# A change to a kernel

A Trainium2 kernel in raw Bass. Each change is traced through the code before it is run; then its result is given, and at the end why.

## The inputs

From the reference program:

~~~python
kernel_name = 'mk_conv_preact_d4_conv_nchw256_r4_1f32fe'
~~~

The reference program's inputs, by name, type and shape:

~~~text
x: float32 [16, 64, 16, 16]
L0_conv_pre_w: float32 [64, 64]
L0_conv_pre_b: float32 [64]
L0_conv_pre_gn_g: float32 [64]
L0_conv_pre_gn_b: float32 [64]
L0_conv_sp_w1: float32 [64, 16]
L0_conv_sp_b1: float32 [16]
L0_conv_sp_w2: float32 [16, 16]
L0_conv_sp_b2: float32 [16]
L0_conv_alpha_w: float32 [16, 24]
L0_conv_alpha_b: float32 [24]
L0_conv_mu_w: float32 [16, 24]
L0_conv_mu_b: float32 [24]
L0_conv_sigma_w: float32 [16, 24]
L0_conv_sigma_b: float32 [24]
L0_conv_mix_w: float32 [16, 24]
L0_conv_mix_b: float32 [24]
L0_conv_gate_w: float32 [16, 4]
L0_conv_gate_b: float32 [4]
L0_conv_post_w: float32 [64, 64]
L0_conv_post_b: float32 [64]
L0_conv_post_gn_g: float32 [64]
L0_conv_post_gn_b: float32 [64]
L1_conv_W_in: float32 [296, 64]
L1_conv_conv_w: float32 [160, 1, 3, 3]
L1_conv_conv_b: float32 [160]
L1_conv_dt_bias: float32 [8]
L1_conv_A_log: float32 [8]
L1_conv_D: float32 [8]
L1_conv_ln_g: float32 [128]
L1_conv_ln_b: float32 [128]
L1_conv_W_out: float32 [64, 128]
L2_conv_Wq: float32 [64, 64]
L2_conv_bq: float32 [64]
L2_conv_Wk: float32 [64, 64]
L2_conv_bk: float32 [64]
L2_conv_Wv: float32 [64, 64]
L2_conv_bv: float32 [64]
L2_conv_Wo: float32 [64, 64]
L2_conv_bo: float32 [64]
L3_conv_weight: float32 [64, 64, 3, 3]
L3_conv_bias: float32 [64]
L3_conv_off_w: float32 [18, 64, 3, 3]
L3_conv_off_b: float32 [18]
L3_conv_mask_w: float32 [9, 64, 3, 3]
L3_conv_mask_b: float32 [9]
~~~

## The kernel

This version passes the check below. Parts that the changes do not touch are left out, as marked.

~~~python
from contextlib import ExitStack
import numpy as np
import concourse.bass as bass
from concourse import mybir
F32 = mybir.dt.float32
BF16 = mybir.dt.bfloat16
ALU = mybir.AluOpType
ACT = mybir.ActivationFunctionType
AX = mybir.AxisListType
B, C, H, W = 16, 64, 16, 16
N = H * W
P = 128
NP = B // 2
# ... lines 14 to 17 left out
HP, WP = H + 2, W + 2
W3 = 3
NH2, HD2 = 8, 8
NQ = B // 4
def ds(start, size):
    return bass.ds(start, size)
class Memory:
    semaphores = None
    def __init__(self, nc, name):
        self.nc, self.name, self.ctx = nc, name, ExitStack()
# ... lines 28 to 32 left out
    def sb(self, name, shape, dt=F32):
        return self.ctx.enter_context(self.nc.sbuf_tensor(f"{self.name}_{name}", shape, dt))
    def ps(self, name, shape, dt=F32):
        return self.ctx.enter_context(self.nc.psum_tensor(f"{self.name}_{name}", shape, dt))
    def sem(self, name):
        return Memory.semaphores.enter_context(self.nc.semaphore(f"{self.name}_{name}"))
    def sems(self, names):
        return [self.sem(n) for n in names.split()]
class Steps:
    def __init__(self, eng, sem, n=0):
        self.eng, self.sem, self.n = eng, sem, n
    def __call__(self, ins):
        ins.then_inc(self.sem, 1)
        self.n += 1
        self.eng.wait_ge(self.sem, self.n)
    def free(self, ins):
        ins.then_inc(self.sem, 1)
        self.n += 1
    def settle(self):
        self.eng.wait_ge(self.sem, self.n)
class NormSignals:
    def __init__(self, mem):
        self.own, self.stats_ready, self.mean_ready, self.sp_ready, self.spread_ready, self.var_ready, self.sd_ready = (
            mem.sems("norm_own norm_stats norm_mean norm_sp norm_spread norm_var norm_sd"))
        self.norms = self.own_steps = 0
class GroupNorm:
# ... lines 59 to 61 left out
        self.turn = signals.norms
        self.avg, self.mean, self.spread = avg, mean, spread
        self.bn, self.mv = mem.sb(name + "_bn", [P, NP, 6]), mem.sb(name + "_mv", [P, NP, 2])
        self.d, self.sp, self.var, self.sd, self.scale, self.shift = (
            mem.sb(f"{name}_{n}", [P, NP]) for n in ("d", "sp", "var", "sd", "scale", "shift"))
    def vector(self, dve, source, bias=None, gamma=None, beta=None):
        on, turn = self.signals, self.turn
# ... lines 69 to 77 left out
        dve.sem_inc(on.stats_ready, 1)
        dve.wait_ge(on.mean_ready, turn)
# ... lines 80 to 82 left out
        dve.wait_ge(on.spread_ready, turn)
        dve.tensor_scalar(self.sp[:], self.spread, EPS, None, ALU.add).then_inc(on.var_ready, 1)
        dve.wait_ge(on.sd_ready, turn)
# ... lines 86 to 96 left out
    def tensor(self, pe):
        on, turn = self.signals, self.turn
        pe.wait_ge(on.stats_ready, turn)
        pe.matmul(self.mean, self.avg[:], self.mv[:, :, 0], start=True, stop=True).then_inc(on.mean_ready, 1)
        pe.wait_ge(on.sp_ready, turn)
        pe.matmul(self.spread, self.avg[:], self.var[:], start=True, stop=True).then_inc(on.spread_ready, 1)
    def scalar(self, act):
        on, turn = self.signals, self.turn
        act.wait_ge(on.var_ready, turn)
        act.activation(self.sd[:], self.sp[:], ACT.Sqrt).then_inc(on.sd_ready, 1)
def layer0(nc, ins, signals, x, x_in, avg2):
    with Memory(nc, "L0") as m:
# ... lines 109 to 124 left out
        (loaded, own, xn_ready, y1_ready, norm1_ready, z_ready, s1_ready, h1_ready, s2_ready, h2_ready, sel_ready,
         par_ready, exp_in, exp_out, coef_ready) = m.sems(
            "loaded own xn_ready y1_ready norm1_ready z_ready s1_ready h1_ready s2_ready h2_ready sel_ready "
            "par_ready exp_in exp_out coef_ready")
        (uu_ready, e_ready, poly_ready, t_ready, t_used, norm2_ready, out_ready, added) = m.sems(
# ... lines 130 to 133 left out
        with nc.Block() as block:
            @block.sync
            def _(sp):
                for dst, src in LOADS:
                    sp.dma_start(dst, ins[src]).then_inc(loaded, 16)
            @block.vector
            def _(dve):
# ... lines 141 to 154 left out
                dve.sem_inc(norm1_ready, 1)
# ... lines 156 to 162 left out
                per_basis = lambda v: v[:, :].unsqueeze(2).broadcast_to([P, NP, NB])
# ... lines 164 to 167 left out
                dve.sem_inc(exp_in, 1)
# ... lines 169 to 180 left out
                dve.sem_inc(coef_ready, 1)
# ... lines 182 to 186 left out
                dve.sem_inc(t_ready, 2)
                with dve.Fori(0, NP // 2) as i:
                    for q in range(2):
                        k = 2 * i + q
                        dve.wait_ge(t_ready, k + 1)
                        for j in range(NB):
                            dve.tensor_scalar(poly[:, q, j, :], z[:, ds(k, 1), :], zc1[:, ds(k, 1), j], zc0[:, ds(k, 1), j],
# ... lines 194 to 202 left out
                dve.sem_inc(norm2_ready, 1)
# ... lines 204 to 208 left out
            def _(pe):
# ... lines 210 to 223 left out
                pe.sem_inc(t_used, 2)
                pe.wait_ge(coef_ready, 1)
                with pe.Fori(0, NP // 2) as i:
                    for q in range(2):
                        k = 2 * i + q
                        pe.matmul(y2[:, ds(k, 1), :], w_post[:], z[:, ds(k, 1), :], start=True, stop=False)
                        pe.wait_ge(t_ready, k + 3)
                        for j in range(NB):
                            mm = pe.matmul(y2[:, ds(k, 1), :], w_post[:], t[:, q, j:j + 1, :], start=False, stop=(j == NB - 1))
# ... lines 233 to 235 left out
            def _(act):
# ... lines 237 to 254 left out
                with act.Fori(0, NP // 2) as i:
                    for q in range(2):
                        k = 2 * i + q
                        act.wait_ge(t_ready, k + 1)
                        for j in range(NB):
                            act.activation(uu[:, q, j, :], z[:, ds(k, 1), :], ACT.Square, scale=inv[:, ds(k, 1), j],
                                           bias=minus_mu[:, ds(k, 1), j]).then_inc(uu_ready, 1)
# ... lines 262 to 268 left out
def pad_stack(nc, pool, edge_ready, xpad, stack):
    pool.memset(xpad[:], 0.0).then_inc(edge_ready, 1)
    pool.wait_ge(edge_ready, 1)
    pool.memset(stack[C:P, :, H * WP + WP:HP * WP], 0.0).then_inc(edge_ready, 1)
def send_stack(sp, xpad_ready, stack_in, xpad, stack):
    for g in range(NQ):
        sp.wait_ge(xpad_ready, 2 * g + 2)
        src = xpad[:, 2 * g:2 * g + 2, :]
        dst = stack[:, 4 * g:4 * g + 4, :].rearrange("p (n e) s -> p n e s", e=2)
        for e in range(2):
            sp.dma_start(dst[0:C, :, e, :], src[C * e:C * e + C]).then_inc(stack_in[g], 16)
            sp.dma_start(dst[C:P, :, e, 0:(HP - 1) * WP], src[C * e:C * e + C, :, WP:HP * WP]).then_inc(stack_in[g], 16)
def image(stack, b, n=1):
    return stack[:, ds(b, n), :].rearrange("p n (r c) -> p n r c", c=WP)
# ... lines 283 to 285 left out
def layer1(nc, ins, signals, x, avg2):
    with Memory(nc, "L1") as m:
        w_in, cw = m.sb("w_in", [P, DI + 32]), m.sb("cw", [P, 6, DI + 32])
        w_tap = m.sb("w_tap", [P, 6, DI + 32])
        w_z, w_dt, w_out, w_out2, w_cen = m.sb("w_z", [P, DI]), m.sb("w_dt", [P, 32]), m.sb("w_out", [P, C]), m.sb("w_out2", [P, P]), m.sb("w_cen", [P, C])
        w_g = m.sb("w_g", [P, C])
        ident, center, ones = m.sb("ident", [P, P]), m.sb("center", [P, P]), m.sb("ones", [P, C])
        quarter, vec = m.sb("quarter", [P, 4]), m.sb("vec", [P, 7])
        a_exp, b_out = m.sb("a_exp", [P, 1]), m.sb("b_out", [P, 1])
        xpad, stack = m.sb("xpad", [P, NP, HP * WP]), m.sb("stack", [P, B, HP * WP])
        dt, dt_e, da = m.sb("dt", [P, NQ, N]), m.sb("dt_e", [P, NQ, N]), m.sb("da", [P, NQ, N])
        xs, zs, bc = m.sb("xs", [P, 4, N]), m.sb("zs", [P, 4, N]), m.sb("bc", [P, NQ, N])
        b_t, bt_all, da_t, v = m.sb("b_t", [P, 2, 4, 32]), m.sb("bt_all", [P, NQ, 2, 4, DS1]), m.sb("da_t", [P, NQ, 2, 4, NH1]), m.sb("v", [P, 2, 4, DI])
# ... lines 299 to 305 left out
        (loaded, weights_in, own, edge_ready, xpad_ready, tap_ready, g_ready, cen_ps, cen_ready, dt_ps, dt_v, dt_exp, dt_ln, act_own, da_tps, bc_conv, bc_ready) = m.sems(
            "loaded weights_in own edge_ready xpad_ready tap_ready g_ready cen_ps cen_ready dt_ps dt_v dt_exp dt_ln act_own da_tps bc_conv bc_ready")
        stack_in = m.sems("stack_in0 stack_in1 stack_in2 stack_in3")
        (conv_ready, acts_ready, bt_ready, xt_ready, bt_copied, v_ready, kv_ps, kv_ready, y_ps, y_own, y_ready, cen_y, sq_ready, o_ready,
         var_ready, o_copied) = m.sems(
            "conv_ready acts_ready bt_ready xt_ready bt_copied v_ready kv_ps kv_ready y_ps y_own y_ready cen_y sq_ready o_ready var_ready o_copied")
        added, sd_ready, sd_in = m.sems("added sd_ready sd_in")
        LOADS = [(w_in[:], "w_in"), (w_z[:], "w_z"), (w_dt[:], "w_dt"), (w_out[:], "w_out"), (w_out2[:], "w_out2"),
                 (ident[:], "ident"), (center[:], "center"), (ones[:], "ones"), (quarter[:], "quarter"), (vec[:], "l1_vec")]
        LOADS += [(cw[C * e:C * e + C, 3 * k:3 * k + 3, :], ins["conv_w"][2 * k + e:2 * k + e + 1].broadcast_to([C, 3, DI + 32]))
                  for k, e in ((0, 0), (0, 1), (1, 0))]
        with nc.Block() as block:
            @block.sync
            def _(sp):
                for dst, src in LOADS:
                    sp.dma_start(dst, ins[src] if isinstance(src, str) else src).then_inc(loaded, 16)
# ... lines 322 to 324 left out
            def _(pool):
                pad_stack(nc, pool, edge_ready, xpad, stack)
                pool.wait_ge(edge_ready, 2)
                pool.memset(cw[C:P, 3:6, :], 0.0).then_inc(edge_ready, 1)
# ... lines 329 to 331 left out
            def _(dve):
                gn.vector(dve, lambda p: x[:, p, :])
                dve.wait_ge(edge_ready, 4)
                for p in range(NP):
                    dst = xpad[:, p, :].rearrange("p (r c) -> p r c", c=WP)[:, 1:1 + H, 1:1 + W]
                    dve.tensor_scalar(dst, x[:, p, :].rearrange("p (r c) -> p r c", c=W), gn.scale[:, p:p + 1], gn.shift[:, p:p + 1],
                                      ALU.mult, ALU.add).then_inc(xpad_ready, 1)
                dve.wait_ge(loaded, 16 * len(LOADS))
                dve.tensor_tensor(w_tap[:], cw[:], w_in[:, :].unsqueeze(1).broadcast_to([P, 6, DI + 32]), ALU.mult).then_inc(tap_ready, 1)
                dve.tensor_scalar(w_g[:], w_out[:], vec[:, 3:4], None, ALU.mult).then_inc(g_ready, 1)
                dve.wait_ge(cen_ps, 2)
                dve.tensor_copy(w_cen[:], k_ps[:, 0, 0:C]).then_inc(cen_ready, 1)
                dve.tensor_copy(b_out[:], k_ps[:, 0, C:C + 1]).then_inc(cen_ready, 1)
# ... lines 345 to 348 left out
                dve.sem_inc(dt_v, 1)
# ... lines 350 to 352 left out
                dve.sem_inc(dt_v, 1)
# ... lines 354 to 358 left out
                dve.sem_inc(y_ready, 2)
                dve.sem_inc(o_copied, 2)
                with dve.Fori(0, NQ) as q:
                    dve.tensor_copy(b_t[:, :, :, DS1:2 * DS1].rearrange("p h j k -> p (h j) k"),
                                    bt_all[:, ds(q, 1)].rearrange("p q h j k -> p (q h j) k")).then_inc(bt_copied, 1)
                    dve.wait_ge(xt_ready, q + 1)
                    for h in range(2):
                        dve.tensor_tensor(v[:, h].rearrange("p j (h d) -> p (j h) d", d=HD1),
                                          t_ps[:, h].rearrange("p j (h d) -> p (j h) d", d=HD1),
                                          da_t[:, ds(q, 1), h].rearrange("p q j h -> p (q j h)").unsqueeze(2).broadcast_to([P, 4 * NH1, HD1]),
                                          ALU.mult).then_inc(v_ready, 1)
                    dve.wait_ge(kv_ps, q + 1)
                    dve.tensor_tensor(kv[:], k_ps[:, 0, 0:DI].unsqueeze(1).broadcast_to([P, 4, DI]),
                                      quarter[:, :].unsqueeze(2).broadcast_to([P, 4, DI]), ALU.mult).then_inc(kv_ready, 1)
# ... lines 373 to 382 left out
                    dve.tensor_copy(o_all[:, ds(2 * q, 2), :], k_ps[:]).then_inc(o_copied, 1)
                    dve.wait_ge(var_ready, q + 1)
                    dve.tensor_copy(var_all[:, ds(2 * q, 2), :], t_y[:, 0:2, :]).then_inc(o_copied, 1)
                dve.wait_ge(o_copied, 2 * NQ + 2)
                for h in range(2):
                    r = slice(4 * h, 4 * h + 4)
                    step(dve.tensor_scalar(var_all[:, r, :], var_all[:, r, :], EPS, None, ALU.add))
                    dve.sem_inc(sd_in, 1)
                for h in range(2):
                    r = slice(4 * h, 4 * h + 4)
# ... lines 393 to 397 left out
            def _(act):
# ... lines 399 to 408 left out
                with act.Fori(0, NQ) as q:
# ... lines 410 to 415 left out
                for h in range(2):
                    r = slice(4 * h, 4 * h + 4)
# ... lines 418 to 420 left out
            def _(pe):
# ... lines 422 to 424 left out
                pe.matmul(k_ps[:, 0, 0:C], center[:], w_g[:], start=True, stop=True).then_inc(cen_ps, 1)
                pe.matmul(k_ps[:, 0, C:C + 1], w_out2[:], vec[:, 4:5], start=True, stop=True).then_inc(cen_ps, 1)
                for g in range(NQ):
# ... lines 428 to 449 left out
                def quad(q, more):
                    pe.wait_ge(o_copied, 2 * q + 2)
                    pe.wait_ge(acts_ready, 2 * q + 1)
                    for h in range(2):
                        for j in range(4):
                            mm = pe.transpose(t_ps[:, h, j, :], xs[:, j, h * P:(h + 1) * P], ident[:])
# ... lines 456 to 467 left out
                    for j in range(4):
                        mm = pe.matmul(t_y[:, j, :], kv[:, j, :], bc[:, ds(q, 1), :], start=True, stop=True)
# ... lines 470 to 477 left out
                    for j in range(4):
                        mm = pe.matmul(k_ps[C * (j % 2):C * (j % 2) + C, j // 2, :], w_cen[:], y[:, j, :], start=True, stop=True)
                    mm.then_inc(o_ready, 1)
                    pe.wait_ge(sq_ready, q + 1)
                    for j in range(4):
                        mm = pe.matmul(t_y[C * (j % 2):C * (j % 2) + C, j // 2, :], ones[:], sq[:, j, :], start=True, stop=True)
                    mm.then_inc(var_ready, 1)
                for g in range(NQ):
# ... lines 486 to 490 left out
                for g in range(NQ):
                    for h in range(2):
                        mm = pe.transpose(t_ps[:, g // 2, 2 * (g % 2) + h, :], da[:, g, h * P:(h + 1) * P], ident[:])
                mm.then_inc(da_tps, 1)
                pe.wait_ge(bc_ready, 1)
                for g in range(NQ):
                    for h in range(2):
                        mm = pe.transpose(z_ps[:, g, h * P:(h + 1) * P], bc[:, g, h * P:(h + 1) * P], ident[:])
                mm.then_inc(bt_ready, 1)
                pe.wait_ge(y_ready, 2)
                proj_z(0)
                with pe.Fori(0, NQ - 1) as q:
                    quad(q, True)
                quad(NQ - 1, False)
def layer2(nc, ins, signals, x, avg2):
    TOP = 48
    with Memory(nc, "L2") as m:
        w_q, w_k, w_v, ident = (m.sb(n, [P, P]) for n in ("w_q", "w_k", "w_v", "ident"))
        w_o, b_v, vec = m.sb("w_o", [P, 2, C]), m.sb("b_v", [P, P]), m.sb("vec", [P, 3])
# ... lines 510 to 516 stand in the diff
        ctx, ctx_r, ctx_n, ctx_c = m.sb("ctx", [P, 2, 2, N]), m.sb("ctx_r", [P, 16]), m.sb("ctx_n", [P, 2, 2, 4 * HD2]), m.sb("ctx_c", [P, P])
# ... lines 518 to 524 stand in the diff
        stacked = m.sems("stacked0 stacked1 stacked2 stacked3")
        (max_ps, max_read, mx_turned, m_ready, m_stacked, s_ready, e_ready, ev_done, ctx_ready, ctx_turned, ctx_normed, ctx_back,
         ctx_copied, o_ready, o_added, v_x_ready, norm_own, passed) = m.sems(
            "max_ps max_read mx_turned m_ready m_stacked s_ready e_ready ev_done ctx_ready ctx_turned ctx_normed ctx_back "
            "ctx_copied o_ready o_added v_x_ready norm_own passed")
        LOADS = [(t[:], n) for t, n in ((w_q, "w_q"), (w_k, "w_k"), (w_v, "w_v"), (ident, "ident"), (w_o, "w_o"), (b_v, "b_v"), (vec, "l2_vec"))]
        with nc.Block() as block:
            @block.sync
            def _(sp):
# ... lines 534 to 579 stand in the diff
                        n = 2 * i + b
                        pool.wait_ge(ev_done, 2 * n + 2)
                        pool.tensor_copy(v_x[:, b, :, :, 0:HD2],
                                         v_all[:, ds(i, 1), :, b, :].rearrange("p i t (h d) -> p (i t) h d", d=HD2)).then_inc(v_x_ready, 1)
            @block.vector
            def _(dve):
                gn.vector(dve, lambda p: x[:, p, :])
                for p in range(NP):
                    dve.tensor_scalar(xn[:, p, :], x[:, p, :], gn.scale[:, p:p + 1], gn.shift[:, p:p + 1],
                                      ALU.mult, ALU.add).then_inc(xn_ready, 1)
                step = Steps(dve, own)
                for g in range(NQ):
                    for s in range(2):
                        dve.wait_ge(hi_ready, 2 * g + s + 1)
                        step(dve.tensor_tensor(rest[:, s], full[:, s], parts[:, g, s, 0], ALU.subtract))
                        step(dve.tensor_copy(parts[:, g, s, 1], rest[:, s]))
                        dve.tensor_tensor(parts[:, g, s, 2], rest[:, s], parts[:, g, s, 1], ALU.subtract).then_inc(parts_ready, 1)
                for h in range(2):
                    dve.wait_ge(v_ps_ready, h + 1)
                    dve.tensor_tensor(v_all[:, 4 * h:4 * h + 4].rearrange("p n t e c -> p (n t) (e c)"),
                                      ring[:, 2 * h:2 * h + 2].rearrange("p a (t c) -> p (a t) c", c=P),
                                      b_v[:, :].unsqueeze(1).broadcast_to([P, 8, P]), ALU.add).then_inc(v_all_ready, 1)
                dve.sem_inc(max_read, 2)
                dve.sem_inc(o_added, 1)
                def largest(n, b, k):
                    if k == 0:
                        dve.wait_ge(mx_turned, n + 1)
                    dve.wait_ge(max_ps, 8 * n + k + 1)
                    head = 4 * (k % 2) + k // 2
                    dve.tensor_reduce(mx[:, b, :, head], ring[:, k % 2].rearrange("p (q s) -> p q s", q=2), AX.X, ALU.max).then_inc(max_read, 1)
                def split_max(n, b):
                    dve.wait_ge(mx_turned, n + 3)
                    dve.wait_ge(m_stacked, 64 * n + 64)
                    dve.tensor_scalar(m_parts[:, b, 0], m_ps[0:8, 0:N], -1.0, None, ALU.mult).then_inc(m_ready, 1)
                    dve.wait_ge(m_ready, 2 * n + 1)
                    dve.scalar_tensor_tensor(out=m_parts[:, b, 1], in0=m_ps[0:8, 0:N], scalar=-1.0, in1=m_parts[:, b, 0],
                                             op0=ALU.mult, op1=ALU.subtract).then_inc(m_ready, 1)
                def normalize(n):
                    dve.wait_ge(ctx_turned, n + 3)
                    cols = a_ps[:, :].rearrange("p (g q j k) -> p (g q) j k", g=2, q=2, j=4)
                    dve.reciprocal(ctx_r[:].rearrange("p (a j) -> p a j", j=4), cols[:, :, :, HD2]).then_inc(norm_own, 1)
                    dve.wait_ge(norm_own, n + 1)
                    for q in range(2):
                        ins_ = dve.tensor_tensor(ctx_n[:, q].rearrange("p g (j d) -> p g j d", d=HD2), cols[:, q::2, :, 0:HD2],
                                                 ctx_r[:].rearrange("p (g q j) -> p g q j", g=2, q=2)[:, :, q, :].unsqueeze(3).broadcast_to([P, 2, 4, HD2]),
                                                 ALU.mult).then_inc(ctx_normed, 1)
                def take_back(n):
                    dve.wait_ge(ctx_back, n + 1)
                    dve.tensor_copy(ctx_c[:], a_ps[:, 0:P]).then_inc(ctx_copied, 1)
                def add(n, i, b):
                    half = slice(C * b, C * b + C)
# ... lines 631 to 638 stand in the diff
                        if k == 1 and S:
                            split_max(n - 1, 1 - b)
                        if k == 3 and D:
                            normalize(n - 3)
                        if k == 5 and D:
                            take_back(n - 3)
                        if k == 7 and D:
                            add(n - 3, i - 2 + b, 1 - b)
                turns(dve, turn)
            @block.scalar
            def _(act):
                gn.scalar(act)
                act.wait_ge(loaded, 16 * len(LOADS))
                for g in range(NQ):
                    for s, src, ready in ((0, ring[:, g], q_ps_ready), (1, k_bank(g), k_ps_ready)):
                        act.wait_ge(ready, g + 1)
                        if g:
                            act.wait_ge(parts_ready, 2 * g)
                        act.activation(full[:, s], src, ACT.Identity, bias=vec[:, s:s + 1]).then_inc(full_ready, 1)
                        act.wait_ge(full_ready, 2 * g + s + 1)
# ... lines 659 to 666 stand in the diff
                            act.wait_ge(s_ready, 8 * c + k + 1)
                            if k in (0, 4):
                                act.wait_ge(ev_done, 2 * c + 3 + k // 4)
                            act.activation(e[:, k], ring[:, 2 + k % 2], ACT.Exp, scale=HD2 ** -0.5).then_inc(e_ready, 1)
                        if k == 1 and D:
                            act.wait_ge(ev_done, 2 * (c - 1) + 6)
                            act.wait_ge(ctx_turned, c)
                            act.activation(ctx[:, 1 - b], ctx_ps[:, 1 - b], ACT.Copy).then_inc(ctx_ready, 1)
                turns(act, turn, lag=2)
            @block.tensor
            def _(pe):
                gn.tensor(pe)
                pe.wait_ge(loaded, 16 * len(LOADS))
                for g in range(NQ):
                    pe.wait_ge(xn_ready, 2 * g + 2)
                    if g == 0:
                        pe.wait_ge(xn_ready, NP)
                    pe.matmul(ring[:, g], w_q[:], xn[:, 2 * g:2 * g + 2, :], start=True, stop=True).then_inc(q_ps_ready, 1)
                    pe.matmul(k_bank(g), w_k[:], xn[:, 2 * g:2 * g + 2, :], start=True, stop=True).then_inc(k_ps_ready, 1)
                for h in range(2):
                    pe.wait_ge(hi_ready, 4 * h + 4)
                    for p in range(4 * h, 4 * h + 4):
                        for t in range(2):
                            mm = pe.matmul(ring[:, p // 2, (2 * (p % 2) + t) * P:(2 * (p % 2) + t + 1) * P], xn[:, p, t * P:(t + 1) * P], w_v[:],
                                           start=True, stop=True)
                    mm.then_inc(v_ps_ready, 1)
                pe.sem_inc(mx_turned, 2)
                pe.sem_inc(ev_done, 4)
# ... lines 695 to 714 stand in the diff
                    pe.wait_ge(v_x_ready, c + 1)
                    pe.wait_ge(ctx_ready, c + 1)
                    for t in range(2):
                        for j in range(4):
# ... lines 719 to 734 stand in the diff
                                mm = pe.transpose(m_ps[0:8, q * P:(q + 1) * P], mx[:, 1 - b, q, :], ident[:])
                            mm.then_inc(mx_turned, 1)
                        if k == 1 and D:
                            context(n - 3, 1 - b, 1)
                        if k == 2 and D:
                            pe.wait_ge(ctx_ready, n)
                            pe.wait_ge(o_added, n - 2)
                            for g in range(2):
                                for q in range(2):
                                    mm = pe.transpose(a_ps[:, (2 * g + q) * P:(2 * g + q + 1) * P], ctx[:, 1 - b, g, q * P:(q + 1) * P], ident[:])
                            mm.then_inc(ctx_turned, 1)
# ... lines 746 to 752 stand in the diff
                            half = slice(C * (1 - b), C * (1 - b) + C)
                            for q in range(2):
                                mm = pe.matmul(a_ps[half, N + q * P:N + (q + 1) * P], w_o[:, q, :], ctx_c[:], start=True, stop=True)
# ... lines 756 to 773 stand in the diff
    TW = 2 * KK * C // 3
    CH = 4
    THIRD = TN // 3
    with Memory(nc, "L3") as m:
        w_off, w_all = m.sb("w_off", [P, 6, 32]), m.sb("w_all", [P, 2 * KK * C])
        sel_f, sel = m.sb("sel_f", [P, 3, P]), m.sb("sel", [P, 3, P], BF16)
        grid, w_grid, vec = m.sb("grid", [P, N]), m.sb("w_grid", [P, 32]), m.sb("vec", [P, 3])
        xpad, stack = m.sb("xpad", [P, NP, HP * WP]), m.sb("stack", [P, B, HP * WP])
        off, sig = m.sb("off", [P, NQ, N]), m.sb("sig", [P, NQ, N])
        hat, mask = m.sb("hat", [P, TN]), m.sb("mask", [C, TN])
        rest, parts = m.sb("rest", [P, 2, THIRD]), m.sb("parts", [P, 3, TN], BF16)
        hats = m.sb("hats", [P, 2, 2, TN], BF16)
        xn, t_sb = m.sb("xn", [P, 2, N]), m.sb("t_sb", [P, 2, 2, 2 * KK * C])
        cols, s = m.sb("cols", [P, 2, 2 * N]), m.sb("s", [P, 2, 2, 2 * N])
        row_ps, col_ps, acc = m.ps("row_ps", [P, 2, 2, 2 * N]), m.ps("col_ps", [P, 2, 2 * N]), m.ps("acc", [P, 2, 2 * N])
        off_ps = lambda g: row_ps[:, g // 2, g % 2, 0:N]
        gn = GroupNorm(m, signals, "gn", avg2, acc[:, 0, 0:NP], acc[:, 1, 0:NP])
        off_dram = nc.dram_tensor("L3_offsets", (B, 3 * KK, N), F32, kind="Internal").ap()
        hat_dram = nc.dram_tensor("L3_hat_parts", (B // CH, 2, CH, H, 3, TN), BF16, kind="Internal").ap()
        (loaded, edge_ready, xpad_ready, sel_ready, off_conv, off_ready, off_stored, dist_ready, hat_ready, masked, hi_ready,
         rest_ready, mid_ready, parts_ready, hats_stored, hat_in) = m.sems(
            "loaded edge_ready xpad_ready sel_ready off_conv off_ready off_stored dist_ready hat_ready masked hi_ready "
            "rest_ready mid_ready parts_ready hats_stored hat_in")
        stack_in = m.sems("stack_in0 stack_in1 stack_in2 stack_in3")
        (hats_in, xn_ready, row_ready, col_ready, col_read, s_ready, s_used, added, passed) = m.sems(
            "hats_in xn_ready row_ready col_ready col_read s_ready s_used added passed")
        LOADS = [(w_off[:], "w_off"), (w_all[:], "w_all"), (sel_f[:], "sel"), (grid[:], "grid"), (w_grid[:], "w_grid"),
                 (vec[:], "l3_vec")]
        def hat_split(eng):
            def weigh_hat(c, j):
                cut = slice(THIRD * j, THIRD * j + THIRD)
                eng.wait_ge(hat_ready, 3 * c + j + 1)
                eng.tensor_tensor(hat[0:C, cut], hat[0:C, cut], mask[:, cut], ALU.mult).then_inc(masked, 1)
            def take_rest(c, j):
                cut = slice(THIRD * j, THIRD * j + THIRD)
                if not isinstance(c, int) or 3 * c + j > 1:
                    eng.wait_ge(parts_ready, 3 * c + j - 1)
                eng.wait_ge(hi_ready, 3 * c + j + 1)
                eng.tensor_tensor(rest[:, j % 2], hat[:, cut], parts[:, 0, cut], ALU.subtract).then_inc(rest_ready, 1)
            def take_last(c, j):
                cut = slice(THIRD * j, THIRD * j + THIRD)
                eng.wait_ge(mid_ready, 3 * c + j + 1)
                eng.tensor_tensor(parts[:, 2, cut], rest[:, j % 2], parts[:, 1, cut], ALU.subtract).then_inc(parts_ready, 1)
            return ((weigh_hat, 0), (weigh_hat, 1), (take_rest, 0), (weigh_hat, 2), (take_rest, 1), (take_last, 0),
                    (take_rest, 2), (take_last, 1), (take_last, 2))
        with nc.Block() as block:
            @block.sync
            def _(sp):
                for dst, src in LOADS:
                    sp.dma_start(dst, ins[src] if isinstance(src, str) else src).then_inc(loaded, 16)
                sp.wait_ge(edge_ready, 2)
                send_stack(sp, xpad_ready, stack_in, xpad, stack)
                def store_offsets(quads):
                    for j in range(4):
                        dst = off_dram.rearrange("(g j) r n -> j r g n", j=4)[j]
                        sp.dma_start(dst[0:2 * KK, quads], off[32 * j:32 * j + 2 * KK, quads]).then_inc(off_stored, 16)
                        sp.dma_start(dst[2 * KK:, quads], sig[32 * j + 2 * KK:32 * j + 3 * KK, quads]).then_inc(off_stored, 16)
                def load_positions(c):
                    four = off_dram[ds(CH * c, CH)]
                    for k in range(2):
                        src = four[:, KK * k:KK * k + KK].rearrange("u r n -> u (r n)").unsqueeze(1).broadcast_to([CH, H, TN])
                        sp.dma_start(hat[C * k:C * k + C, :], src).then_inc(hat_in, 16)
                    sp.dma_start(mask[:], four[:, 2 * KK:].rearrange("u r n -> u (r n)").unsqueeze(1).broadcast_to([CH, H, TN])).then_inc(hat_in, 16)
                def store_hats(c):
                    for j in range(3):
                        cut = slice(THIRD * j, THIRD * j + THIRD)
                        sp.wait_ge(parts_ready, 3 * c + j + 1)
                        sp.sem_inc(passed, 1)
                        sp.dma_start(hat_dram[ds(c, 1), :, :, :, :, cut].rearrange("c k u y t n -> (c k u y) t n"),
                                     parts[:, :, cut]).then_inc(hats_stored, 16)
                    sp.wait_ge(hats_stored, 48 * c + 48)
                    sp.sem_inc(passed, 1)
                def load_hats(n, c, b):
                    for k in range(2):
                        src = hat_dram[ds(c, 1), k, 2 * b:2 * b + 2].rearrange("c e y t n -> (c y t) e n")
                        sp.dma_start(hats[64 * k:64 * k + 3 * H, b], src).then_inc(hats_in, 16)
                    sp.wait_ge(hats_in, 32 * n + 32)
                    sp.sem_inc(passed, 1)
                def next_chunk(i, more):
                    store_hats(i + 1)
                    for b in range(2):
                        sp.wait_ge(s_used, KK * (2 * i + b) + 11)
                        sp.sem_inc(passed, 1)
# ... lines 857 to 860 left out
                store_offsets(slice(0, 1))
                sp.wait_ge(off_stored, 128)
                load_positions(0)
                sp.wait_ge(off_ready, 2 * NQ)
                store_offsets(slice(1, NQ))
# ... lines 866 to 871 left out
                with sp.Fori(0, B // CH - 2) as i:
                    next_chunk(i, True)
                next_chunk(B // CH - 2, False)
            @block.gpsimd
            def _(pool):
# ... lines 877 to 879 left out
                with pool.Fori(1, B // CH) as c:
# ... lines 881 to 883 left out
            def _(dve):
                gn.vector(dve, lambda p: x[:, p, :])
                dve.wait_ge(edge_ready, 2)
                for p in range(NP):
                    dst = xpad[:, p, :].rearrange("p (r c) -> p r c", c=WP)[:, 1:1 + H, 1:1 + W]
                    dve.tensor_scalar(dst, x[:, p, :].rearrange("p (r c) -> p r c", c=W), gn.scale[:, p:p + 1], gn.shift[:, p:p + 1],
# ... lines 890 to 892 left out
                def norm(n, b):
                    dve.tensor_scalar(xn[:, b, :], x[:, ds(n, 1), :], gn.scale[:, ds(n, 1)], gn.shift[:, ds(n, 1)], ALU.mult, ALU.add).then_inc(xn_ready, 1)
# ... lines 895 to 898 left out
                dve.sem_inc(s_ready, 2)
                dve.sem_inc(added, 2)
                def sample(n, b, t, c):
# ... lines 902 to 905 left out
                    dve.tensor_tensor(s[:, q], row_ps[:, q], cols[:, q:q + 1].broadcast_to([P, 2, 2 * N]), ALU.mult).then_inc(s_ready, 1)
                def pair(n, b, more, _):
# ... lines 908 to 915 left out
                    dve.scalar_tensor_tensor(out=x[:, ds(n, 1), :], in0=acc[:, b, 0:N], scalar=vec[:, 2:3], in1=x[:, ds(n, 1), :],
# ... lines 917 to 920 left out
            def _(act):
                gn.scalar(act)
                act.wait_ge(loaded, 16 * len(LOADS))
                for g in range(NQ):
# ... lines 925 to 927 left out
                def make_hat(c, j):
                    cut = slice(THIRD * j, THIRD * j + THIRD)
# ... lines 930 to 933 left out
                def take_first(c, j):
                    cut = slice(THIRD * j, THIRD * j + THIRD)
                    act.wait_ge(masked, 3 * c + j + 1)
                    if not isinstance(c, int) or c > 0:
                        act.wait_ge(hats_stored, 48 * c)
                    act.activation(parts[:, 0, cut], hat[:, cut], ACT.Copy).then_inc(hi_ready, 1)
                def take_second(c, j):
                    cut = slice(THIRD * j, THIRD * j + THIRD)
                    act.wait_ge(rest_ready, 3 * c + j + 1)
                    act.activation(parts[:, 1, cut], rest[:, j % 2], ACT.Copy).then_inc(mid_ready, 1)
# ... lines 944 to 947 left out
                def take_t(b, c, k, r):
                    act.wait_ge(col_ready, c + 1)
                    act.activation(t_sb[:, b, k // 3, ds(k % 3 * TW, TW)], col_ps[:, r, 0:TW], ACT.Copy).then_inc(col_read, 1)
# ... lines 951 to 973 left out
            def _(pe):
                gn.tensor(pe)
                pe.wait_ge(loaded, 16 * len(LOADS))
                for g in range(NQ):
# ... lines 978 to 984 left out
                pe.sem_inc(s_used, 2)
                def weigh(b, c, k, r):
                    if not isinstance(c, int) or c > 1:
# ... lines 988 to 999 left out
                def samples(n, b, t):
# ... lines 1001 to 1005 left out
                    for h in range(2):
                        for e in range(2):
                            mm = pe.matmul(acc[C * e:C * e + C, b, 0:N], t_sb[:, b, h, (KK * e + t) * C:(KK * e + t + 1) * C],
# ... lines 1009 to 1013 left out
                pe.wait_ge(off_ready, 2 * NQ)
# ... lines 1015 to 1034 left out
def pairs(eng, pair):
    with eng.Fori(0, NP // 2 - 1) as i:
# ... lines 1037 to 1040 left out
def program(nc, ins, out, layers=4):
    Memory.semaphores = ExitStack()
    with Memory.semaphores, Memory(nc, "all") as m:
        x, avg2 = m.sb("x", [P, NP, N]), m.sb("avg2", [P, P])
        x_in, x_out = m.sems("x_in x_out")
# ... lines 1046 to 1068 left out
def lay_out(a):
    f = np.float32
    part = np.arange(P)
    t = {"x": a["x"]}
    t["avg2"] = (part[:, None] // 2 == part[None, :] // 2).astype(f) / f(2)
    t["avg8"] = (part[:, None] // 8 == part[None, :] // 8).astype(f) / f(8)
# ... lines 1075 to 1081 left out
    group_k, parity_k = part // 32, part // 16 % 2
    group_c, parity_c = part % C // 16, part // C
# ... lines 1084 to 1089 left out
    none = np.zeros((C, DI), f)
# ... lines 1091 to 1094 left out
    t["ident"] = np.eye(P, dtype=f)
    t["center"] = np.eye(P, dtype=f) - f(1 / DI)
    t["ones"] = np.full((P, C), 1 / DI, f)
    t["quarter"] = (part[:, None] // 32 == np.arange(4)).astype(f)
# ... lines 1099 to 1103 left out
    order = np.arange(C).reshape(4, 2, HD2).transpose(1, 2, 0).reshape(C)
    t["w_q"], t["w_k"], t["w_v"] = two_blocks(a["L2_conv_Wq"][order].T), two_blocks(a["L2_conv_Wk"][order].T), two_blocks(a["L2_conv_Wv"].T)
    t["w_o"] = two_blocks(a["L2_conv_Wo"].T).reshape(P, 2, C)
# ... lines 1107 to 1109 left out
    w_off = np.zeros((2, C, 2, W3, 32), f)
# ... lines 1111 to 1113 left out
    t["w_all"] = two_blocks(a["L3_conv_weight"].transpose(1, 2, 3, 0).reshape(C, -1))
    bias = np.concatenate([a["L3_conv_off_b"][0::2], a["L3_conv_off_b"][1::2], a["L3_conv_mask_b"]])
    t["l3_vec"] = np.stack([np.tile(np.pad(bias, (0, 32 - 27)), 4), -(part % H).astype(f), np.tile(a["L3_conv_bias"], 2)], 1)
    k, r = np.divmod(part, 3)
    col = part[None, :]
    rows = [(part[:, None] < 48) & (k[:, None] == 8 * h + col // W) for h in range(2)]
    k = (part - 64) // 3
    t["sel"] = np.stack(rows + [(part[:, None] >= 64) & (part[:, None] < 112) & (k[:, None] == col % W)], 1).astype(f)
# ... lines 1122 to 1142 left out
~~~

## The check

Each version is built for the chip and then run in the instruction-level simulator with its race detector on. The run must end, and the outputs must be finite and agree with the reference within bounds. A version can fail by a data race, a semaphore race, a deadlock, NaN or inf, wrong values, a read of memory that it has not written, or a refusal by the build. The simulator fills memory that was never written with NaN and refuses most reads of bytes that still belong to an earlier tile.

## Change 1, to the kernel above

~~~diff
--- before.py
+++ after.py
@@ -510,7 +510,7 @@
         xn = m.sb("xn", [P, NP, N])
         full, rest = m.sb("full", [P, 2, 2 * N]), m.sb("rest", [P, 2, 2 * N])
         parts = m.sb("parts", [P, 4, 2, 3, 2 * N], BF16)
-        k_st, q_st = m.sb("k_st", [P, 4, B, N], BF16), m.sb("q_st", [P, 2, 4, B, N], BF16)
+        k_st, q_st = m.sb("k_st", [P, NQ, 4, 2, 2, N], BF16), m.sb("q_st", [P, 2, NQ, 4, 2, 2, N], BF16)
         v_all, v_x = m.sb("v_all", [P, NP, 2, 2, C]), m.sb("v_x", [P, 2, 2, NH2, 32])
         e = m.sb("e", [P, 8, 2 * N])
         mx, m_parts = m.sb("mx", [P, 2, 2, 8]), m.sb("m_parts", [8, 2, 2, N], BF16)
@@ -518,7 +518,7 @@
         ring, ctx_ps, a_ps, m_ps = m.ps("ring", [P, 4, 2 * N]), m.ps("ctx_ps", [P, 2, 2 * N]), m.ps("a_ps", [P, 2 * N]), m.ps("m_ps", [P, 2 * N])
         k_bank = lambda g: [ctx_ps[:, 0], ctx_ps[:, 1], a_ps[:], m_ps[:]][g]
         gn = GroupNorm(m, signals, "gn", avg2, a_ps[:, 0:NP], m_ps[:, 0:NP])
-        scratch = [nc.dram_tensor(f"L2_{n}_parts", (2, 3, HD2, 4, B, N), BF16, kind="Internal").ap() for n in "qk"]
+        scratch = [nc.dram_tensor(f"L2_{n}_parts", (NQ, 3, 2, HD2, 4, 2, 2 * N), BF16, kind="Internal").ap() for n in "qk"]
         (loaded, own, filled, xn_ready, q_ps_ready, k_ps_ready, full_ready, hi_ready, parts_ready, v_ps_ready, v_all_ready,
          pool_own) = m.sems("loaded own filled xn_ready q_ps_ready k_ps_ready full_ready hi_ready parts_ready v_ps_ready v_all_ready pool_own")
         stored = m.sems("stored0 stored1 stored2 stored3")
@@ -534,46 +534,42 @@
                 for dst, src in LOADS:
                     sp.dma_start(dst, ins[src]).then_inc(loaded, 16)
                 sp.sem_inc(m_stacked, 128)
-                sp.wait_ge(filled, 4)
                 for g in range(NQ):
-                    sp.wait_ge(parts_ready, 2 * g + 2)
-                    two = slice(2 * g, 2 * g + 2)
                     for s in range(2):
+                        sp.wait_ge(parts_ready, 2 * g + s + 1)
                         for b in range(2):
-                            for h in range(2):
-                                dst = scratch[s].rearrange("e t d h (b n) s -> b e (d h) t n s", b=2)[b, h, :, :, two]
-                                src = parts[C * b + 32 * h:C * b + 32 * h + 32, g, s].rearrange("p t (n s) -> p t n s", n=2)
-                                sp.dma_start(dst, src).then_inc(stored[g], 16)
-                    sp.wait_ge(stored[g], 128)
+                            dst = scratch[s][g].rearrange("t e d p b n -> b (e d p) t n")[b]
+                            sp.dma_start(dst, parts[C * b:C * b + C, g, s]).then_inc(stored[g], 16)
+                    sp.wait_ge(stored[g], 64)
+                    sp.wait_ge(filled, 2 * g + 2)
                     for h in range(2):
-                        for s, pieces in ((0, [(slot, part, 1) for slot, part in enumerate((0, 0, 0, 1, 1, 2))]),
-                                          (1, [(0, 0, 3), (3, 0, 2), (5, 0, 1)])):
-                            for slot, part, count in pieces:
-                                rows = slice(64 * h + HD2 * slot, 64 * h + HD2 * (slot + count))
-                                dst = (q_st[rows, h] if s == 0 else k_st[rows]).rearrange("r h (b n) s -> r (h b) n s", b=2)[:, :, two]
-                                src = scratch[s][h, part:part + count].rearrange("t d h (b n) s -> (t d) (h b) n s", b=2)[:, :, two]
-                                sp.dma_start(dst, src).then_inc(stacked[g], 16)
-                with sp.Fori(0, NP) as i:
-                    for b in range(2):
-                        n = 2 * i + b
+                        for slot, part, count in ((0, 0, 3), (3, 1, 2), (5, 2, 1)):
+                            rows = slice(64 * h + HD2 * slot, 64 * h + HD2 * (slot + count))
+                            src = scratch[0][g, part, h].rearrange("d p b n -> d (p b n)").unsqueeze(0).broadcast_to([count, HD2, 4 * 4 * N])
+                            sp.dma_start(q_st[rows, h, g].rearrange("r p b n s -> r (p b n s)"), src).then_inc(stacked[g], 16)
+                            src = scratch[1][g, 0:count, h].rearrange("t d p b n -> t d (p b n)")
+                            sp.dma_start(k_st[rows, g].rearrange("r p b n s -> r (p b n s)"), src).then_inc(stacked[g], 16)
+                with sp.Fori(0, NQ) as i:
+                    for j in range(4):
+                        n, b = 4 * i + j, j % 2
                         sp.wait_ge(m_ready, 2 * n + 2)
                         sp.sem_inc(passed, 1)
                         for h in range(2):
                             for t in range(2):
-                                dst = q_st[64 * h + TOP + t:64 * h + TOP + t + 1, h, :, ds(NP * b + i, 1), :]
+                                dst = q_st[64 * h + TOP + t:64 * h + TOP + t + 1, h, ds(i, 1), :, b, j // 2, :].rearrange("t i p s -> (t i) p s")
                                 sp.dma_start(dst, m_parts[4 * h:4 * h + 4, b, t, :]).then_inc(m_stacked, 16)
                         sp.wait_ge(m_stacked, 64 * n + 192)
                         sp.sem_inc(passed, 1)
             @block.gpsimd
             def _(pool):
-                pool.memset(q_st[:], 0.0).then_inc(filled, 1)
-                pool.wait_ge(filled, 1)
-                for h in range(2):
-                    pool.memset(k_st[64 * h + 32:64 * h + 64], 1.0).then_inc(filled, 1)
-                    pool.wait_ge(filled, 2 + h)
+                for g in range(NQ):
+                    pool.memset(q_st[:, :, g].bitcast(F32) if False else q_st[:, :, g], 0.0).then_inc(filled, 1)
+                    pool.memset(k_st[:, g], 1.0).then_inc(filled, 1)
+                pool.wait_ge(filled, 2 * NQ)
                 pool.memset(v_x[:], 0.0).then_inc(pool_own, 1)
                 pool.wait_ge(pool_own, 1)
-                pool.memset(v_x[:, :, :, :, HD2:HD2 + 1], 1.0).then_inc(filled, 1)
+                pool.memset(v_x[:, :, :, :, HD2:HD2 + 1], 1.0).then_inc(pool_own, 1)
+                pool.wait_ge(pool_own, 2)
                 pool.wait_ge(v_all_ready, 2)
                 with pool.Fori(0, NP) as i:
                     for b in range(2):
@@ -631,8 +627,8 @@
                     dve.wait_ge(o_ready, n + 1)
                     dve.scalar_tensor_tensor(out=x[half, ds(i, 1), :], in0=a_ps[half, N:2 * N], scalar=vec[half, 2:3], in1=x[half, ds(i, 1), :],
                                              op0=ALU.add, op1=ALU.add).then_inc(o_added, 1)
-                def turn(i, b, A, S, D):
-                    n = 2 * i + b
+                def turn(g, j, A, S, D):
+                    n, i, b = 4 * g + j, 2 * g + j // 2, j % 2
                     for k in range(8):
                         if A:
                             largest(n, b, k)
@@ -659,8 +655,8 @@
                         act.activation(parts[:, g, s, 0], src, ACT.Identity, bias=vec[:, s:s + 1]).then_inc(hi_ready, 1)
                 act.sem_inc(e_ready, 2)
                 act.sem_inc(ctx_ready, 2)
-                def turn(i, b, A, S, D):
-                    n = 2 * i + b
+                def turn(g, j, A, S, D):
+                    n, b = 4 * g + j, j % 2
                     c = n - 2
                     for k in range(8):
                         if A:
@@ -695,20 +691,22 @@
                 pe.sem_inc(ctx_turned, 2)
                 pe.wait_ge(v_all_ready, 2)
                 pe.wait_ge(hi_ready, 2 * NQ)
-                pe.wait_ge(stacked[0], 18 * 16)
+                pe.wait_ge(stacked[0], 12 * 16)
                 def largest(n, k, at):
                     h, p = k % 2, k // 2
+                    g, j = at
                     pe.wait_ge(max_read, 8 * n + k + 1)
                     for q in range(2):
-                        mm = pe.matmul(ring[:, k % 2, q * N:(q + 1) * N], q_st[:, h, p, ds(at, 1), q * P:(q + 1) * P], k_st[:, p, ds(at, 1), :],
+                        mm = pe.matmul(ring[:, k % 2, q * N:(q + 1) * N], q_st[:, h, ds(g, 1), p, j % 2, j // 2, q * P:(q + 1) * P], k_st[:, ds(g, 1), p, j % 2, j // 2, :],
                                        start=True, stop=True)
                     mm.then_inc(max_ps, 1)
                 def scores(c, k, at):
                     p, t = k // 2, k % 2
+                    g, j = at
                     if k == 0:
                         pe.wait_ge(m_stacked, 64 * c + 192)
                     pe.wait_ge(e_ready, 8 * c + k + 1)
-                    pe.matmul(ring[:, 2 + k % 2], k_st[:, p, ds(at, 1), t * P:(t + 1) * P], q_st[:, :, p, ds(at, 1), :],
+                    pe.matmul(ring[:, 2 + k % 2], k_st[:, ds(g, 1), p, j % 2, j // 2, t * P:(t + 1) * P], q_st[:, :, ds(g, 1), p, j % 2, j // 2, :],
                               start=True, stop=True).then_inc(s_ready, 1)
                 def context(c, b, g):
                     pe.wait_ge(e_ready, 8 * c + 4 * g + 6)
@@ -719,16 +717,16 @@
                             mm = pe.matmul(ctx_ps[32 * j:32 * j + 32, b, g * N:(g + 1) * N], v_x[:, b, t, 4 * g + j, :],
                                            e[:, 4 * g + 2 * (j // 2) + t, (j % 2) * N:(j % 2 + 1) * N], start=(t == 0), stop=(t == 1))
                     mm.then_inc(ev_done, 1)
-                def turn(i, b, A, S, D):
-                    n = 2 * i + b
-                    C_ = not isinstance(i, int) or 2 <= n < B + 2
+                def turn(g, j, A, S, D):
+                    n, b = 4 * g + j, j % 2
+                    scored = not isinstance(g, int) or 2 <= n < B + 2
                     for k in range(8):
                         if A:
-                            largest(n, k, NP * b + i)
-                        if C_:
-                            scores(n - 2, k, NP * b + i - 1)
+                            largest(n, k, (g, j))
+                        if scored:
+                            scores(n - 2, k, (g, j - 2) if j >= 2 else (g - 1, j + 2))
                         if k == 0 and S:
-                            if not isinstance(i, int) or n > 1:
+                            if not isinstance(g, int) or n > 1:
                                 pe.wait_ge(m_ready, 2 * n - 2)
                             pe.wait_ge(max_read, 8 * n + 2)
                             for q in range(2):
@@ -746,7 +744,7 @@
                         if k == 4 and D:
                             pe.wait_ge(ctx_normed, 2 * (n - 3) + 2)
                             pe.transpose(a_ps[:, 0:P], ctx_n[:].rearrange("p q g c -> p (q g c)"), ident[:]).then_inc(ctx_back, 1)
-                        if k == 5 and C_:
+                        if k == 5 and scored:
                             context(n - 2, b, 0)
                         if k == 6 and D:
                             pe.wait_ge(ctx_copied, n - 2)
@@ -756,18 +754,16 @@
                             mm.then_inc(o_ready, 1)
                     if isinstance(n, int) and n == 3:
                         for g in range(1, NQ):
-                            pe.wait_ge(stacked[g], 18 * 16)
+                            pe.wait_ge(stacked[g], 12 * 16)
                 turns(pe, turn)
 def turns(eng, turn, lag=0):
     for n in range(4):
-        enter = n < B if lag == 0 else n >= lag
-        turn(n // 2, n % 2, enter, n >= 1, n >= 3)
-    with eng.Fori(2, NP) as i:
-        for b in range(2):
-            turn(i, b, True, True, True)
-    for n in range(B, B + 3):
-        enter = False if lag == 0 else n < B + lag
-        turn(n // 2, n % 2, enter, n == B, True)
+        turn(0, n, n >= lag, n >= 1, n >= 3)
+    with eng.Fori(1, NQ) as g:
+        for j in range(4):
+            turn(g, j, True, True, True)
+    for j in range(3):
+        turn(NQ, j, j < lag, j == 0, True)
 def layer3(nc, ins, signals, x, avg2):
     KK = 9
     TN = KK * N
~~~

### Trace

1. The diff, hunk by hunk:
   - `k_st` becomes `[P, NQ, 4, 2, 2, N]` and `q_st` becomes `[P, 2, NQ, 4, 2, 2, N]`, with quad g ahead of head pair p, half b and pair-in-quad.
   - `scratch` becomes `(NQ, 3, 2, HD2, 4, 2, 2 * N)`.
   - `sync`: stores drop to 4 DMAs per quad (`stored[g]` 64) and stacking to 12 (`stacked[g]` 192). `filled` is awaited per quad, and the max rows are written in a loop over quads.
   - `gpsimd`: memsets run per quad on `filled`, and the ones in `v_x` move to `pool_own`.
   - `vector`, `scalar`, `tensor`: `turn(i, b, ...)` becomes `turn(g, j, ...)`. `largest` and `scores` take a pair `(g, j)`, and `C_` becomes `scored`.
   - `turns` loops `Fori(1, NQ)` with 4 turns per trip.

2. Sizes. Old `k_st` held 4·16·256 = 16384 bf16 per partition; the new one holds 4·4·2·2·256 = 16384. `q_st` stays at 32768. SBUF use does not change.

3. Do the stores land where the loads read? The host `order` gives partition = 32e + 4d + p, and the scratch view `"t e d p b n -> b (e d p) t n"` has the same row order. Each side is [64, 3, 512]. Counts are 2·2·16 = 64 per quad, matching `sp.wait_ge(stored[g], 64)`. The new wait `2 * g + s + 1` matches the vector engine's one increment per (g, s), issued after the third part; the first two parts were awaited through `hi_ready` and `step`. This agrees.

4. Stacking. `((0, 0, 3), (3, 1, 2), (5, 2, 1))` puts q part 0 in slots 0–2, part 1 in 3–4 and part 2 in 5, the old list (0,0,0,1,1,2). The k pieces are parts 0–2, 0–1 and 0. The q source is [3, 8, 4096] against a destination of [24, 4096]; `load_positions` already pairs [4, 16, 2304] with 64 rows, so such a pairing is accepted. 2·3·2·16 = 192 equals `12 * 16`.

5. Fill order. The per-quad memsets give `filled` 2g+2 after quad g, and the stacking DMAs for g wait on that. A Q7 core serves instructions in order and completion needs all eight cores, so the counts rise in order. All of `k_st` starts at 1.0, which covers rows 48–49; `q_st` starts at zero. The dead `bitcast` branch is never evaluated. The `v_x` ones are closed by `pool.wait_ge(pool_own, 2)` before the copies.

6. Max rows. The destination `[1, 1, 4, N]` merges to [1, 4, N] against `m_parts[4h:4h+4, b, t, :]`, 1024 elements each. The merge joins two dimensions of size 1, so the address is unchanged. `m_stacked` still gains 64 per n.

7. `turns`. Tensor: n = 0..3 enter, g = 1..3 gives n = 4..15, and the tail is n = 16..18 with no entry. Scalar with lag 2 enters at n = 2..17. S ends at n = 16. The old sequence is reproduced. The vector `i = 2 * g + j // 2` gives n = 3 the pair 1 − 2 + 1 = 0, as before.

8. `scores` index at entry: n = 2 gives (0, 0), n = 4 gives (0, 2), n = 16 gives (3, 2). These are right if `g` keeps its value throughout the k loop.

9. Does `g` keep its value? The tensor engine's `turn` now has a parameter `g`, and under `if k == 2 and D:` stands `for g in range(2):` around the transposes into `a_ps`. That loop is in the body of `turn` itself, not in a nested function, so it rebinds the parameter. From k = 3 to 7 `g` is the Python integer 1. The old parameter was `i`, so the same inner loop was harmless then.

10. First turn affected: D is `n >= 3`, so n = 3, called as `turn(0, 3, True, True, True)`. At k = 0, 1, 2 `largest(3, k, (0, 3))` is right. At k = 3, `largest(3, 3, (1, 3))` reads `q_st[:, h, ds(1, 1), ...]` and `k_st[:, ds(1, 1), ...]`: quad 1 instead of quad 0. `scores(1, 3, (1, 1))` does the same.

11. Is quad 1 ordered before those reads? The only wait so far is `pe.wait_ge(stacked[0], 12 * 16)`. The waits on `stacked[1..3]` stand under `n == 3` after the k loop, so they come after the k = 3..7 matmuls. Other path: `pe.wait_ge(m_stacked, 64 * c + 192)` at c = 0 and 1 shows that `sync` has passed the stacking code, so quad 1's DMAs have been issued. That does not show that they landed: the Trainium skill states that two DMAs through one queue may finish their writes out of order and that only the full completion count shows landing. `sync` itself never waits on `stacked`. No wait on `stacked[1]` stands before the matmul reads.

12. Could this instead be an unwritten read? Quad 1's memsets precede its DMAs through `filled` 4, and those DMAs were issued before the `m_stacked` increments that the tensor engine awaited. The bytes therefore hold at least the fill, finite.

13. Later turns. In trip g = 1 the rebinding gives the same number and is harmless. In trips g = 2 and 3, k = 3..7 read quad 1 (or quad 0 for j < 2 in `scores`) in place of their own. For n = 8..15 heads 3 to 7 use another image's q and k, so attention would be wrong even if every DMA had landed. In the tail, `scores(14, 3, (0, 2))` replaces quad 3.

14. Waits after the rebinding. All tensor-engine semaphore targets use n, k and c, not `g`, and n was computed at entry. Counts stay complete, so no hang follows. The vector and scalar `turn` bodies show no inner `for g`.

15. Weighing: layout, counts and fills close. The rebound `g` gives a read of quad 1's `q_st` and `k_st` at n = 3 with no wait on `stacked[1]` before it, likely a race. Wrong values from n = 3 onward come second, and would be the visible fault if the race went unreported. The forecast is a data race between the stacking DMAs of quad 1 and the matmuls of turn 3.

Verdict before the run: it fails with a data race (chance of passing: 3 in 100).

### Result

The version was refused by the build.

~~~text
AssertionError: Cannot rearrange SBTensorHandle or PSumTensorHandle across different partitions
  line 1136, in kernel: program(nc, ins, out)
  line 1052, in program: layer2(nc, ins, signals, x, avg2)
  line 532, in layer2: @block.sync
  line 559, in _: dst = q_st[64 * h + TOP + t:64 * h + TOP + t + 1, h, ds(i, 1), :, b, j // 2, :].rearrange("t i p s -> (t i) p s")
~~~

## Trying a fix

The message refuses a rearrange that involves the partition dimension. Indexing `q_st` with the row slice, `h`, `ds(i, 1)`, `b` and `j // 2` leaves [1, 1, 4, N]; the pattern "t i p s -> (t i) p s" then merges partition dimension `t` with free dimension `i`. Step 6 found the address unchanged, but the library forbids the merge whatever the sizes. The change added it when it moved the quad ahead of the head pair. A repair has to keep `t` alone. The earlier line sent [1, 4, 1, N] to a [4, N] source with no rearrange, so dropping it suffices. The other printed rearranges of `q_st` and `k_st` keep `r` first and alone. The refusal hid the rebinding of `g` in steps 9 to 13; the transpose loop needs another variable.

~~~diff
--- before.py
+++ after.py
@@ -557,5 +557,5 @@
                         for h in range(2):
                             for t in range(2):
-                                dst = q_st[64 * h + TOP + t:64 * h + TOP + t + 1, h, ds(i, 1), :, b, j // 2, :].rearrange("t i p s -> (t i) p s")
+                                dst = q_st[64 * h + TOP + t:64 * h + TOP + t + 1, h, ds(i, 1), :, b, j // 2, :]
                                 sp.dma_start(dst, m_parts[4 * h:4 * h + 4, b, t, :]).then_inc(m_stacked, 16)
                         sp.wait_ge(m_stacked, 64 * n + 192)
@@ -738,7 +738,7 @@
                             pe.wait_ge(ctx_ready, n)
                             pe.wait_ge(o_added, n - 2)
-                            for g in range(2):
+                            for u in range(2):
                                 for q in range(2):
-                                    mm = pe.transpose(a_ps[:, (2 * g + q) * P:(2 * g + q + 1) * P], ctx[:, 1 - b, g, q * P:(q + 1) * P], ident[:])
+                                    mm = pe.transpose(a_ps[:, (2 * u + q) * P:(2 * u + q + 1) * P], ctx[:, 1 - b, u, q * P:(q + 1) * P], ident[:])
                             mm.then_inc(ctx_turned, 1)
                         if k == 4 and D:
~~~

The max rows keep their addresses and their 64 counts per image without a partition merge. With `u` in the transpose loop, `g` stays the quad through k = 7, so turns 0 to 3 read only quad 0, and later quads are read after their `stacked` waits. No count or space changes. The remaining risk lies in build steps not yet reached, above all the memset of `q_st[:, :, g]`, which has five free dimensions where the old one had four. A pass is likely. Chance of passing: 77 in 100.

The patched version passed the check.

The pass confirms both hunks together, not on a chip; neither was run alone, and no run showed a race. Dropping the rearrange cures the refusal for the check, and `u` cures the rebinding by the code. The memset of `q_st[:, :, g]`, named as a risk, was accepted. No wait is added, and no part of the change is given up. The earlier line's copy ran from the [4, N] source into the [1, 4, 1, N] destination, not the other way round.

## Why change 1 failed

The rule comes from the message: a rearrange may not merge the partition dimension of a view of an SBTensorHandle or PSumTensorHandle, as in this raw Bass kernel, with another dimension, here even at size 1. The second rule is Python's: a `for` in a function's own body rebinds a parameter of the same name.

On a chip. The build refuses this version, so no program exists and nothing reaches a chip.

The trace in hindsight. Step 6 visited the very line and closed it wrongly: "The merge joins two dimensions of size 1, so the address is unchanged." It worked out the address and assumed that a builder judges by size rather than by which dimension is grouped. The printed SBUF rearranges gave the contrast: "p (n e) s -> p n e s" and "r p b n s -> r (p b n s)" each keep the leading name alone.

Steps 9 to 12, and step 13 apart from its head numbers, follow the code. Step 13's "heads 3 to 7" is loose: by `head = 4 * (k % 2) + k // 2`, k = 3 to 7 in `largest` write columns 5, 2, 6, 3 and 7 of `mx`, and in `scores` k names a head pair and a half of the keys. Step 14's "not `g`" overlooks `pe.wait_ge(e_ready, 8 * c + 4 * g + 6)` in `context`; that `g` is the function's own parameter, passed as 0 or 1, so the rebinding still changes no count.

The race forecast for the failing version was not run, since the build stopped first. The patched version keeps the `stacked` waits at the end of turn 3 and passes, which agrees with steps 9 to 11: their place is late only for the reads that the rebound `g` moved to quad 1. Step 15 ranked this race first, but a build refusal precedes any run.

To carry over. When a layout change adds a rearrange to an SBUF or PSUM view, check that the pattern does not merge the first dimension with another. A partition slice of size 1 is still the partition dimension to the builder. When a parameter is renamed, look for inner loops that already use the new name.
